# A change to a kernel

A Trainium2 kernel in raw Bass. Each change is traced through the code before it is run; then its result is given, and at the end why.

## The inputs

From the reference program:

~~~python
kernel_name = 'mk_decoder_postln_d1_seqx_r8_5a9664'
~~~

The reference program's inputs, by name, type and shape:

~~~text
x: float32 [64, 64, 128]
ctx_1024: float32 [64, 64, 128]
L0_attn_mask: bool [4, 256]
L0_attn_W_qk: float32 [128, 1024]
L0_attn_W_v: float32 [128, 128]
L0_attn_W_out: float32 [128, 128]
L0_attn_b_out: float32 [128]
L0_attn_conv: float32 [8, 21]
L0_xattn_w_igate: float32 [4, 384]
L0_xattn_b_igate: float32 [4]
L0_xattn_w_fgate: float32 [4, 384]
L0_xattn_b_fgate: float32 [4]
L0_xattn_ln_weight: float32 [128]
L0_ffn_shared_up: float32 [1, 128, 512]
L0_ffn_shared_down: float32 [1, 512, 128]
L0_ffn_routed_up: float32 [8, 128, 512]
L0_ffn_routed_down: float32 [8, 512, 128]
L0_ffn_router_w: float32 [128, 8]
~~~

## The kernel

This version passes the check below. Parts that the changes do not touch are left out, as marked.

~~~python
import concourse.bass as bass
from concourse import mybir
from contextlib import ExitStack
F32 = mybir.dt.float32
F32R = mybir.dt.float32r
BF16 = mybir.dt.bfloat16
I32 = mybir.dt.int32
ALU = mybir.AluOpType
ACT = mybir.ActivationFunctionType
AX = mybir.AxisListType
P = 128
B, S, D = 64, 64, 128
NT = B * S // P
GT = 4
NG = NT // GT
W = GT * P
H, DQ = 8, 64
DV = D // H
MAXPOS = 10
NH, DH = 4, 32
# ... lines 21 to 32 stand in the diff
    def __call__(self, ins):
        self.n += 1
        ins.then_inc(self.sem, 1)
        self.eng.wait_ge(self.sem, self.base + self.n)
    def start(self, base):
        self.base, self.n = base, 0
def pause(eng, sem, value, passed):
    eng.wait_ge(sem, value)
    eng.sem_inc(passed, 1)
def spread(ap, shape):
    return ap.unsqueeze(len(shape) - 1).broadcast_to(shape)
def decoder_layer(nc, x, ctx_in, w_qk, w_v, w_out, b_out, conv, w_ig, b_ig, w_fg, b_fg, ln_w,
                  sh_up, sh_down, ro_up, ro_down, router_w, out):
    es = ExitStack()
    def sb(name, shape, dt=F32):
        return es.enter_context(nc.sbuf_tensor(name, shape, dt))
    def sem(name):
        return es.enter_context(nc.semaphore(name))
    bank = [es.enter_context(nc.psum_tensor(f"bank{n}", [P, 512], F32)) for n in range(8)]
    x_tok = x.rearrange("(t a) s d -> (a s) t d", a=2)
# ... lines 53 to 61 stand in the diff
    sup = sb("sup", [P, FF])
    sdn = sb("sdn", [P, FC, D])
    ident = sb("ident", [P, P])
    identb = sb("identb", [P, P], BF16)
    onesb = sb("onesb", [P, P], BF16)
    trib = sb("trib", [P, P], BF16)
# ... lines 68 to 84 left out
    bf = sb("bf", [GR, 1])
    lnw = sb("lnw", [P, D])
# ... lines 87 to 93 stand in the diff
    negmax = sb("negmax", [P, GT, H])
    probT = sb("probT", [P, GT * P])
# ... lines 96 to 99 left out
    res = sb("res", [P, GT, D])
# ... lines 101 to 104 left out
    cs = sb("cs", [P, GT, D])
# ... lines 106 to 108 left out
    qblk = [sb(f"qblk{n}", [P, 2 * GT, NH, S]) for n in range(2)]
# ... lines 110 to 127 left out
    nrm = sb("nrm", [P, GT, NH])
    hst = sb("hst", [P, GT * NH, DH])
# ... lines 130 to 173 stand in the diff
    y0, y1, fin = (a[:, :].rearrange("p (t d) -> p t d", d=D) for a in (wup, wdn, x2T))
# ... lines 175 to 185 stand in the diff
    ld_xr = [sem(f"ld_xr{n}") for n in range(NX)]
    sc_y = [sem(f"sc_y{n}") for n in range(4)]
# ... lines 188 to 197 stand in the diff
        sp.dma_start(wqk, w_qk).then_inc(s["ld_wqk"], 16)
        sp.dma_start(xs[:, :, :], x_tok[:, 0:GT, :]).then_inc(s["xs_ok"], 16)
        sp.dma_start(cin[:, :], conv).then_inc(s["ld_conv"], 16)
        sp.dma_start(gw[0:NH, :], w_ig).then_inc(s["ld_gw"], 16)
        sp.dma_start(gw[NH:2 * NH, :], w_fg).then_inc(s["ld_gw"], 16)
# ... lines 203 to 210 left out
        for a in range(2):
            src = bass.AP(tensor=conv_pad.tensor, offset=S - 1, ap=[[P - 1, S], [S * P, H], [1, S]])
            sp.dma_start(bias[a * S:(a + 1) * S, :, :], src).then_inc(s["ld_bias"], 16)
        sp.dma_start(tok[:, :, :], x_tok).then_inc(s["ld_tok"], 16)
        with sp.Fori(1, NG) as g:
            sp.wait_ge(s["xT_ps"], g)
# ... lines 217 to 254 stand in the diff
            for n in range(NX):
                sp.wait_ge(sc_y[n % 4], 16 * (2 * i - 1 + n // 4))
                load_slots(i * NX + n, n)
        for n in range(4):
            sp.wait_ge(sc_y[n], 16 * SLOT_TILES // 4)
        def final(g, n, first=False):
# ... lines 261 to 271 left out
    def _(pool):
        st = Steps(pool, s["const_p"])
# ... lines 274 to 280 left out
        st(pool.affine_select(out=ident[:, :], in_=ident[:, :], compare_op=ALU.not_equal, fill=1.0,
                              base=0, pattern=[[-1, P]], channel_multiplier=1))
# ... lines 283 to 289 left out
        st(pool.affine_select(out=trib[:, :], in_=trib[:, :], compare_op=ALU.is_gt, fill=0.0, base=0,
                              pattern=[[1, P]], channel_multiplier=-1))
# ... lines 292 to 299 left out
        st(pool.memset(nhot[:, :], -1.0))
        st(pool.affine_select(out=nhot[:, :], in_=nhot[:, :], compare_op=ALU.is_equal, fill=0.0,
# ... lines 302 to 309 stand in the diff
        pool.wait_ge(s["ld_tok"], 16)
        pool.wait_ge(s["ld_attn"], 16 * 3)
        def bias_in(n):
            half = tok[:, n * NT // 2:(n + 1) * NT // 2, :]
            pool.tensor_tensor(half, half, bout[:, :].unsqueeze(1).broadcast_to([P, NT // 2, D]), ALU.add)\
                .then_inc(s["tokb_ok"], 1)
# ... lines 316 to 318 left out
        with pool.Fori(1, NG // 2) as i:
# ... lines 320 to 326 stand in the diff
                c = slice(n * GR // 2, (n + 1) * GR // 2)
                pool.tensor_tensor(rh[q][0:GR, :, :, :].rearrange("r j h s -> r (j h) s")[:, c, :],
                                   spread(nhot[:, c], [GR, GR // 2, S]),
                                   amax[:, :].unsqueeze(1).broadcast_to([GR, GR // 2, S]), ALU.mult).then_inc(s["rh_ok"], 1)
        def weighted(g):
            pool.wait_ge(s["h_ok"], g + 1)
# ... lines 333 to 352 stand in the diff
                pool.indirect_dma_start(routed, bass.IndirectOffsetOnAxis(ap=xr[n][:, :].bitcast(I32)[:, DEST:DEST + 1], axis=0),
                                        yr[n % 4][:, :], None).then_inc(sc_y[n % 4], 16)
        def presum(g, n, i):
            pool.wait_ge(ld_y0[n], 16 * (i + 1))
            pool.tensor_tensor(y0[:, g4(g * GT), :], y0[:, g4(g * GT), :], tok[:, g4(g * GT), :], ALU.add)\
                .then_inc(s["presum_ok"], 1)
# ... lines 359 to 362 left out
    def _(act):
# ... lines 364 to 397 left out
        def group_a(g, q, more, first=False):
# ... lines 399 to 452 left out
        with act.Fori(0, (NG - 2) // 2) as i:
            for n in range(2):
                group_a(2 * i + 1 + n, 1 - n, True)
# ... lines 456 to 466 stand in the diff
            act.wait_ge(s["cT_ps"], g + 1)
            act.activation(cT[q][:, :], bank[1][:, :], ACT.Copy).then_inc(s["cT_ok"], 1)
# ... lines 469 to 496 left out
        def decays(g, k):
            act.wait_ge(s["dd_ps"], GT * g + k + 1)
            act.activation(decay[:, k % 2, :], bank[3 + k % 2][:, 256:512], ACT.Exp).then_inc(s["decay_ok"], 1)
# ... lines 500 to 502 left out
        def rsqrt_h(g):
# ... lines 504 to 518 stand in the diff
            decays(g, 2)
            if after:
                front_values(g + 1, 1 - q)
# ... lines 522 to 534 stand in the diff
        front_values(0, 0)
# ... lines 536 to 563 stand in the diff
        with act.Fori(0, SLOT_TILES // 2) as i:
# ... lines 565 to 567 left out
        def last_a(g, n, i, first=False):
# ... lines 569 to 595 left out
    def _(pe):
        mm = pe.matmul
# ... lines 598 to 671 left out
        def group_a(g, q, more, first=False):
# ... lines 673 to 722 left out
        out_turn(NG - 1, GT - 1)
# ... lines 724 to 735 stand in the diff
                m = pe.transpose(bank[1][:, k * P:(k + 1) * P], cs[:, k, :], ident[:, :])
            m.then_inc(s["cT_ps"], 1)
# ... lines 738 to 755 stand in the diff
            m.then_inc(s["fl_ps"], 1)
        def qk(g, q, k, first):
            t = GT * g + k
            if not (first and k < 2):
                pe.wait_ge(s["c_ok"], t - 1)
            if k == 0:
                pe.wait_ge(s["qblk_ok"], NH * g + NH)
                pe.wait_ge(s["al_ok"], g + 1)
            if k in (0, 2):
                pe.wait_ge(s["rh_ok"], 2 * g + 1 + k // 2)
            bk = bank[3 + k % 2]
            for a in range(2):
                mm(bk[a * S:(a + 1) * S, 0:256], cT[q][:, k * P + a * S:k * P + a * S + S],
                   qblk[q][:, 2 * k + a, :, :], start=True, stop=True)
            for a in range(2):
                mm(bk[a * S:(a + 1) * S, 256:512], al[q][:, :], rh[q][:, 2 * k + a, :, :],
                   start=True, stop=False, skip_group_check=True)
            mm(bk[:, 256:512], identb[:, :], causal[:, :], start=False, stop=True,
               skip_group_check=True).then_inc(s["dd_ps"], 1)
        def av(g, q, k, first):
# ... lines 776 to 780 left out
            for h in range(NH):
                for a in range(2):
                    r = slice(a * S, (a + 1) * S)
                    c = (k % 2) * 132 + h * 33
                    m = mm(bank[5 + k // 2][r, c:c + 33], cmat[r, k % 2, h * S:(h + 1) * S],
# ... lines 786 to 819 stand in the diff
            av(g, q, 2, first)
        pe.wait_ge(s["const_p"], N_CONST)
        pe.wait_ge(s["gw_ok"], 1)
# ... lines 823 to 881 stand in the diff
            pe.wait_ge(ld_xr[n % NX], 16 * (i + 1))
            if not (isinstance(t, int) and t < 2):
                pe.wait_ge(s["xrT_ok"], t - 1)
            pe.transpose(bank[n % 2][:, 0:P], xr[n % NX][:, 0:D], ident[:, :]).then_inc(s["xr_ps"], 1)
# ... lines 886 to 918 left out
    def _(dve):
# ... lines 920 to 926 stand in the diff
        nn = 2 * MAXPOS + 1
        dve.tensor_copy(cpad[:, lo:lo + nn], cin[:, :]).then_inc(s["cpad_ok"], 1)
        dve.tensor_copy(cpad[:, 0:lo], cin[:, 0:1].broadcast_to([H, lo])).then_inc(s["cpad_ok"], 1)
        dve.tensor_copy(cpad[:, lo + nn:P], cin[:, nn - 1:nn].broadcast_to([H, P - lo - nn])).then_inc(s["cpad_ok"], 1)
# ... lines 931 to 936 left out
        for a in range(2):
            dve.wait_ge(s["pw_ok"], a + 1)
            stt(pairw_lo[:, a:H:2, :], bank[2 + a][:, :].rearrange("p (a b) -> p a b", a=4), DQ ** -0.5,
                pairw_hi[:, a:H:2, :], ALU.mult, ALU.subtract).then_inc(s["pwlo_ok"], 1)
# ... lines 941 to 944 left out
        st(dve.memset(one_s[:, :], 1.0))
# ... lines 946 to 953 stand in the diff
        dve.wait_ge(s["ld_small"], 16 * 4)
        st(tsc(lnw[:, :], lnw[:, :], 1.0, None, ALU.add))
# ... lines 956 to 965 left out
        def layernorm(g, mv_sem, rstd_sem, src, dst, done):
            dve.wait_ge(rstd_sem, g + 1)
            for k in range(GT):
                tsc(dst[:, k, :], src[:, k, :], mv[:, k, 0:1], rstd[:, k:k + 1],
                    ALU.subtract, ALU.mult).then_inc(done, 1)
# ... lines 971 to 991 left out
        ast = Steps(dve, s["asteps"])
# ... lines 993 to 996 left out
        def group_a(g, first, more=True):
# ... lines 998 to 1023 left out
        bst = Steps(dve, s["bsteps"])
# ... lines 1025 to 1043 left out
        def cell(g, q, j):
# ... lines 1045 to 1050 left out
            bst(tsc(nv, nv, 1e-6, None, ALU.add))
            bst(dve.reciprocal(nv, nv))
            m = tt(hst[:, 8 * j:8 * j + 8, :], u[:, :, 0:DH], spread(nv, [P, 8, DH]), ALU.mult)
# ... lines 1054 to 1061 stand in the diff
            tt(hst[:, :, :], hst[:, :, :], spread(hmu[:, :], [P, GT * NH, DH]), ALU.subtract).then_inc(s["h_ok"], 1)
        def variance(g):
            dve.wait_ge(s["hsq_ok"], g + 1)
            dve.tensor_reduce(hva[:, :], hsq[:, :, :], AX.X, ALU.add).then_inc(s["hva_ok"], 1)
        def residual_b(g):
# ... lines 1067 to 1071 left out
            tt(res[:, :, :], h3, tok[:, g4(g * GT), :], ALU.add).then_inc(s["res1_ok"], 1)
            dve.wait_ge(s["res1_ok"], g + 1)
            for k in range(GT):
                m = dve.bn_stats(stats[:, k, :], res[:, k, :])
            m.then_inc(s["lnd_ok"], 1)
# ... lines 1077 to 1183 stand in the diff
        def w_out(t, n):
            e = dve.value_load(texpi[0:1, bass.ds(t, 1)], min_val=0, max_val=E - 1)
            if not (isinstance(t, int) and t < 2):
                pause(dve, s["up_ps"], t - 1, s["passed_dve"])
            dve.tensor_copy(wst[:, n % 2, :], wup[:, bass.ds(e * FF, FF)]).then_inc(s["wst_ok"], 1)
        def y_out(t, n, times):
# ... lines 1190 to 1192 left out
            tsc(yr[n % 4][:, :], bank[6 + n % 2][:, 0:D], xr[n % NX][:, GATE:GATE + 1], None,
                ALU.mult).then_inc(s["y_ok"], 1)
        def step(t, n, i):
# ... lines 1196 to 1198 left out
                x_out(t, n)
# ... lines 1200 to 1206 stand in the diff
            for n in range(NX):
                step(i * NX + n, n, i)
# ... lines 1209 to 1256 left out
~~~

## The check

Each version is built for the chip and then run in the instruction-level simulator with its race detector on. The run must end, and the outputs must be finite and agree with the reference within bounds. A version can fail by a data race, a semaphore race, a deadlock, NaN or inf, wrong values, a read of memory that it has not written, or a refusal by the build. The simulator fills memory that was never written with NaN and refuses most reads of bytes that still belong to an earlier tile.

## Change 1, to the kernel above

~~~diff
--- before.py
+++ after.py
@@ -21,12 +21,15 @@
 FF, E = 512, 8
 FC = FF // P
 SLOT_TILES = 2 * NT + E
-ROW = D + 4
+ROW = D + 2
 GATE, DEST = D, D + 1
 DUMP = 9
+REG = B * S + P
+NR = NG // 2
+RT = 2 * GT
 BIG = 1e30
 LN_EPS = 1e-5
-N_CONST, N_TABLES = 14, 18
+N_CONST, N_TABLES = 14, 20
 class Steps:
     def __init__(self, eng, sem):
         self.eng, self.sem, self.base, self.n = eng, sem, 0, 0
@@ -53,9 +56,10 @@
     ctx_tok = ctx_in.rearrange("(t a) s d -> (a s) t d", a=2)
     out_tok = out.rearrange("(t a) s d -> (a s) t d", a=2)
     conv_pad = nc.dram_tensor("conv_pad", (H, S, P), F32, kind="Internal").ap()
-    slots = nc.dram_tensor("slots", (SLOT_TILES * P, ROW), F32, kind="Internal").ap()
+    slots = nc.dram_tensor("slots", (E * REG + SLOT_TILES * P, ROW), F32, kind="Internal").ap()
     routed = nc.dram_tensor("routed", (2 * B * S + DUMP * P, D), F32, kind="Internal").ap()
-    tok = sb("tok", [P, NT, D])
+    tkr = sb("tkr", [P, NT, ROW])
+    tok = tkr[:, :, 0:D]
     x2T = sb("x2T", [P, NT * P])
     wup = sb("wup", [P, E * FF])
     wdn = sb("wdn", [P, E * FC * D])
@@ -87,7 +91,9 @@
     rw = sb("rw", [P, E])
     xs = sb("xs", [P, GT, D])
     xT = sb("xT", [P, W])
-    z = sb("z", [P, H, W])
+    zbuf = sb("zbuf", [P, max(H * W, NT * ROW)])
+    z = zbuf[:, 0:H * W].rearrange("p (h w) -> p h w", h=H)
+    tk1 = zbuf[:, 0:NT * ROW].rearrange("p (t r) -> p t r", r=ROW)
     prob = sb("prob", [P, GT, H * S])
     wqk = prob[:, 0:2, :].rearrange("p a b -> p (a b)")
     wqkT = prob[:, 2:4, :].rearrange("p a (b c) -> p (a b) c", c=P)
@@ -130,44 +136,48 @@
     hmu = sb("hmu", [P, GT * NH])
     hsq = sb("hsq", [P, GT * NH, DH])
     hlw = sb("hlw", [P, GT * NH, DH])
-    x2s = sb("x2s", [P, GT, D])
     hva = sb("hva", [P, GT * NH])
     hln = sb("hln", [P, GT * NH])
     hrs = sb("hrs", [P, GT * NH])
     mvf = [sb(f"mvf{n}", [P, GT, 2]) for n in range(4)]
     rstdf = [sb(f"rstdf{n}", [P, GT]) for n in range(4)]
     shift = [sb(f"shift{n}", [P, GT]) for n in range(4)]
-    lg = sb("lg", [P, NT, E])
-    m8 = sb("m8", [P, NT])
-    cand = sb("cand", [P, NT, E])
-    hot = [sb(f"hot{k}", [P, NT, E]) for k in range(2)]
-    hotb = sb("hotb", [P, NT, E], BF16)
-    gate = [sb(f"gate{k}", [P, NT]) for k in range(2)]
+    lg = sb("lg", [P, RT, E])
+    m8 = sb("m8", [P, RT])
+    cand = sb("cand", [P, RT, E])
+    hot = sb("hot", [P, 2, RT, E])
+    hotb = sb("hotb", [P, RT, E], BF16)
+    psum_e = sb("psum_e", [P, RT])
+    p2nd = sb("p2nd", [P, RT])
     io_e = sb("io_e", [P, E])
-    io_128 = sb("io_128", [P, NT])
+    io_128 = sb("io_128", [1, NT])
     io_tau = sb("io_tau", [1, SLOT_TILES])
-    tote = sb("tote", [P, E, NT])
-    cume = sb("cume", [P, E, NT])
-    segm = sb("segm", [P, E, NT])
-    one8 = sb("one8", [P, E])
-    ntile = sb("ntile", [P, E])
-    ctile = sb("ctile", [P, E])
-    gt = sb("gt", [P, E, NT])
-    sl = sb("sl", [P, NT, E])
-    slot = [sb(f"slot{k}", [P, NT], I32) for k in range(2)]
-    slotf = sb("slotf", [P, NT])
-    dest = sb("dest", [P, 2, NT], I32)
+    io_reg = sb("io_reg", [1, E])
+    rk = sb("rk", [P, 2, RT, E])
+    ext = sb("ext", [P, E, RT + 1])
+    cume = sb("cume", [P, E, RT + 1])
+    segm = sb("segm", [P, E, RT + 1])
+    sl = sb("sl", [P, RT, E])
+    sel = sb("sel", [P, 2, RT, E])
+    slotf = sb("slotf", [P, 2, RT])
+    slot = sb("slot", [P, 2, NT], I32)
+    one8 = sb("one8", [1, E])
+    cnt = sb("cnt", [1, E])
+    padi = sb("padi", [1, E], I32)
+    gt = sb("gt", [1, E, NT])
+    ntile = sb("ntile", [1, E])
+    ctile = sb("ctile", [1, E])
+    skip = sb("skip", [1, E])
     tcmp = sb("tcmp", [1, SLOT_TILES, E])
     texp = sb("texp", [1, SLOT_TILES])
     texpi = sb("texpi", [1, SLOT_TILES], I32)
+    toff = sb("toff", [1, SLOT_TILES])
+    toffi = sb("toffi", [1, SLOT_TILES], I32)
     prefill = x2T[:, 0:DUMP * ROW].rearrange("p (b r) -> p b r", r=ROW)
-    stg = [sb(f"stg{n}", [P, ROW]) for n in range(4)]
-    idx = [sb(f"idx{n}", [P, 1], I32) for n in range(4)]
-    shT = z[:, :, :].rearrange("p (a c) w -> p a c w", a=2)
+    shT = [qblk[a][:, :, :, :].rearrange("p n h s -> p (n h s)").rearrange("p (c w) -> p c w", w=W) for a in range(2)]
     NX = 8
-    qflat = qblk[0][:, :, :, :].rearrange("p n h s -> p (n h s)")
-    xr = [qflat[:, n * ROW:(n + 1) * ROW] for n in range(NX)]
-    yr = [qflat[:, NX * ROW + n * D:NX * ROW + (n + 1) * D] for n in range(4)]
+    xr = [zbuf[:, n * ROW:(n + 1) * ROW] for n in range(NX)]
+    yr = [zbuf[:, NX * ROW + n * D:NX * ROW + (n + 1) * D] for n in range(4)]
     xrT = cT[0][:, 0:2 * P].rearrange("p (a d) -> p a d", a=2)
     wst = prob[:, 0:2, :]
     hT = prob[:, 2:4, :]
@@ -175,11 +185,11 @@
     names = """ld_tok ld_wqk ld_conv ld_bias ld_attn ld_small ld_gw ld_wup ld_wdn ld_sh st_cpad cpad_ok
     const_p const_v wqkT_ps wqkT_ok pw_ps pw_ok gwT_ps gw_ok vsteps xs_ok xT_ps xT_ok xhi_ok xlo_ok
     pwlo_ok z_ps z_ok s_ps v_ps v_ok logit_ok exp_ok pT_ps pT_ok av_ps o_ok oT_ps oT_ok pr_ps
-    res_ok stat_ok mv_ok lnv_ok rstd_ok x1_ok asteps xs1_ok cs_ok x1T_ps x1T_ok cT_ps cT_ok g_ps
+    res_ok stat_ok mv_ok lnv_ok rstd_ok x1_ok asteps cs_ok x1T_ps x1T_ok cT_ps cT_ok g_ps
     fpre_ok ipre_ok fabs_ok fexp_ok flog_ok igsteps al_ok rh_ok mrow_ok emx_ok floor_ok qblk_ok
     vals_ok dd_ps decay_ok c_ok u_ps h_ok hsq_ok hva_ok hn_ok hln_ok hrs_ok res1_ok mv1_ok lnv1_ok
-    rstd1_ok x2_ok bsteps x2T_ps x2Ts_ok lg_ps lg_ok lmax_ok lexp_ok tokb_ok lnd_ok fl_ps hlw_ok
-    tk_ok x2e_ok presum_ok shift_ok rsteps hotb_ok rank_ps texp_ok stage_ok scat0 scat1 scat2 scat3
+    rstd1_ok x2_ok bsteps x2T_ps lg_ps lg_ok lmax_ok lexp_ok tokb_ok lnd_ok fl_ps hlw_ok
+    tk_ok x2e_ok presum_ok shift_ok rsteps hotb_ok rank_ps rk_ok slot_ok cnt_ok toff_ok st_pad iota_ok
     pre_ok shu_ps sh_ok shd_ps base_ok xr_ps xrT_ok up_ps wst_ok hT_ok y_ps y_ok passed_pool
     passed_dve passed_act passed_pe mv2_ok lnv2_ok rstd2_ok fin_ok st_out""".split()
     s = {n: sem(n) for n in names}
@@ -188,10 +198,11 @@
     NY = 4
     ld_y0 = [sem(f"ld_y0_{n}") for n in range(NY)]
     ld_y1 = [sem(f"ld_y1_{n}") for n in range(NY)]
-    scat = [s[f"scat{n}"] for n in range(4)]
+    scat = [sem(f"scat{n}") for n in range(NR)]
     st_o = [sem(f"st_o{n}") for n in range(NY)]
     def g4(t):
         return bass.ds(t, GT)
+    RANKED = [2 * r + 2 for r in range(NR)]
     block = es.enter_context(nc.Block())
     @block.sync
     def _(sp):
@@ -217,38 +228,44 @@
             sp.dma_start(xs[:, :, :], x_tok[:, g4(g * GT), :]).then_inc(s["xs_ok"], 16)
         sp.wait_ge(s["pre_ok"], 1)
         for n in range(SLOT_TILES // DUMP):
-            sp.dma_start(slots[n * DUMP * P:(n + 1) * DUMP * P, :].rearrange("(b p) r -> p b r", p=P),
-                         prefill[:, :, :]).then_inc(s["st_out"], 16)
+            rows = slice(E * REG + n * DUMP * P, E * REG + (n + 1) * DUMP * P)
+            sp.dma_start(slots[rows, :].rearrange("(b p) r -> p b r", p=P), prefill[:, :, :]).then_inc(s["st_out"], 16)
         sp.dma_start(sup[:, :], sh_up[0]).then_inc(s["ld_sh"], 16)
         sp.dma_start(sdn[:, :, :], sh_down[0].rearrange("(c p) h -> p c h", p=P)).then_inc(s["ld_sh"], 16)
         sp.dma_start(wup[:, :].rearrange("p (e f) -> p e f", e=E), ro_up.rearrange("e h f -> h e f")).then_inc(s["ld_wup"], 16)
         sp.dma_start(wdn[:, :].rearrange("p (e c h) -> p e c h", e=E, c=FC),
                      ro_down.rearrange("e (c p) h -> p e c h", p=P)).then_inc(s["ld_wdn"], 16)
-        def stage_b(g, first=False):
-            if not first:
-                sp.wait_ge(s["x1T_ps"], g)
-            sp.wait_ge(s["x1_ok"], GT * g + GT)
-            sp.dma_start(xs[:, :, :], tok[:, g4(g * GT), :]).then_inc(s["xs1_ok"], 16)
-            if not first:
+        def context(g):
+            if g > 0:
                 sp.wait_ge(s["cT_ps"], g)
                 sp.wait_ge(s["vals_ok"], g)
-            sp.dma_start(cs[:, :, :], ctx_tok[:, g4(g * GT), :]).then_inc(s["cs_ok"], 16)
-        def keep_x2(g):
+            sp.dma_start(cs[:, :, :], ctx_tok[:, g * GT:g * GT + GT, :]).then_inc(s["cs_ok"], 16)
+        def second_copy(g):
+            r = slice(g * GT, g * GT + GT)
             sp.wait_ge(s["x2_ok"], GT * g + GT)
-            sp.dma_start(tok[:, g4(g * GT), :], x2s[:, :, :]).then_inc(s["tk_ok"], 16)
-        sp.wait_ge(s["xT_ps"], NG)
-        stage_b(0, True)
-        stage_b(1)
-        stage_b(2)
-        with sp.Fori(3, NG) as g:
-            stage_b(g)
-            keep_x2(g - 3)
+            if g > 0:
+                sp.wait_ge(s["tk_ok"], 16 * g)
+            sp.dma_start(tk1[:, r, 0:D], tok[:, r, :]).then_inc(s["tk_ok"], 16)
+        context(0)
+        context(1)
+        context(2)
+        sp.wait_ge(s["iota_ok"], 1)
+        for g in range(3, NG):
+            context(g)
+            second_copy(g - 3)
         for g in range(NG - 3, NG):
-            keep_x2(g)
-        for n in range(4):
-            sp.wait_ge(scat[n], 16 * 2 * NT // 4)
+            second_copy(g)
+        sp.wait_ge(s["cnt_ok"], 1)
+        for e in range(E):
+            row = sp.value_load(padi[0:1, e:e + 1], min_val=0, max_val=E * REG - P)
+            sp.dma_start(slots[bass.ds(row, P), :], slots[E * REG + e * P:E * REG + e * P + P, :]).then_inc(s["st_pad"], 16)
+        sp.wait_ge(s["toff_ok"], 1)
+        sp.wait_ge(s["st_pad"], 16 * E)
+        for b in range(NR):
+            sp.wait_ge(scat[b], 16 * 2 * RT)
         def load_slots(t, n):
-            sp.dma_start(xr[n][:, :], slots[bass.ds(t * P, P), :]).then_inc(ld_xr[n], 16)
+            row = sp.value_load(toffi[0:1, bass.ds(t, 1)], min_val=0, max_val=E * REG + (SLOT_TILES - 1) * P)
+            sp.dma_start(xr[n][:, :], slots[bass.ds(row, P), :]).then_inc(ld_xr[n], 16)
         for n in range(NX):
             load_slots(n, n)
         with sp.Fori(1, SLOT_TILES // NX) as i:
@@ -302,8 +319,10 @@
                               base=0, pattern=[[1, GR]], channel_multiplier=-1))
         st(pool.iota(io_e[:, :], [[-1, E]], base=E, channel_multiplier=0, allow_small_or_imprecise_dtypes=True))
         st(pool.iota(io_128[:, :], [[P, NT]], base=0, channel_multiplier=0, allow_small_or_imprecise_dtypes=True))
+        st(pool.iota(io_reg[:, :], [[REG, E]], base=0, channel_multiplier=0, allow_small_or_imprecise_dtypes=True))
         st(pool.iota(io_tau[:, :], [[1, SLOT_TILES]], base=0, channel_multiplier=0, allow_small_or_imprecise_dtypes=True))
-        st(pool.iota(dest[:, :, :], [[B * S, 2], [P, NT]], base=0, channel_multiplier=1))
+        st(pool.iota(ext[:, :, 0], [[REG, E]], base=0, channel_multiplier=0, allow_small_or_imprecise_dtypes=True))
+        st(pool.iota(tkr[:, :, :].bitcast(I32)[:, :, DEST], [[P, NT]], base=0, channel_multiplier=1))
         st(pool.memset(prefill[:, :, :], 0.0))
         pool.iota(prefill[:, :, :].bitcast(I32)[:, :, DEST], [[P, DUMP]], base=2 * B * S,
                   channel_multiplier=1).then_inc(s["pre_ok"], 1)
@@ -320,7 +339,7 @@
             for n in range(2):
                 x_lo(2 * i + n, n)
         def maxima(g, q):
-            if not (isinstance(g, int) and g < 2):
+            if g >= 2:
                 pool.wait_ge(s["dd_ps"], GT * (g - 1))
             pool.wait_ge(s["mrow_ok"], g + 1)
             for n in range(2):
@@ -333,20 +352,25 @@
             pool.tensor_tensor(hlw[:, :, :].rearrange("p (k h) d -> p k (h d)", k=GT),
                                hst[:, :, :].rearrange("p (k h) d -> p k (h d)", k=GT),
                                lnw[:, :].unsqueeze(1).broadcast_to([P, GT, D]), ALU.mult).then_inc(s["hlw_ok"], 1)
+        def scatter(g):
+            pool.wait_ge(s["slot_ok"], g // 2 + 1)
+            pool.wait_ge(s["tk_ok"], 16 * (g + 1))
+            for t in range(g * GT, g * GT + GT):
+                for k, rows in enumerate((tkr, tk1)):
+                    pool.indirect_dma_start(slots, bass.IndirectOffsetOnAxis(ap=slot[:, k, t:t + 1], axis=0),
+                                            rows[:, t, :], None).then_inc(scat[g // 2], 16)
+        pool.wait_ge(s["s_ps"], NT)
+        pool.iota(tk1[:, :, :].bitcast(I32)[:, :, DEST], [[P, NT]], base=B * S, channel_multiplier=1).then_inc(s["iota_ok"], 1)
+        pool.wait_ge(s["iota_ok"], 1)
         maxima(0, 0)
-        maxima(1, 1)
-        with pool.Fori(0, (NG - 2) // 2) as i:
-            for n in range(2):
-                weighted(2 * i + n)
-                maxima(2 * i + 2 + n, n)
-        weighted(NG - 2)
-        weighted(NG - 1)
-        pool.wait_ge(s["st_out"], 16 * (SLOT_TILES // DUMP))
-        with pool.Fori(0, NT // 2) as i:
-            for n in range(4):
-                pause(pool, s["stage_ok"], 4 * i + n + 1, s["passed_pool"])
-                pool.indirect_dma_start(slots, bass.IndirectOffsetOnAxis(ap=idx[n][:, 0:1], axis=0),
-                                        stg[n][:, :], None).then_inc(scat[n], 16)
+        for g in range(NG):
+            if g + 1 < NG:
+                maxima(g + 1, (g + 1) % 2)
+            if g >= 4:
+                scatter(g - 4)
+            weighted(g)
+        for g in range(NG - 4, NG):
+            scatter(g)
         with pool.Fori(0, SLOT_TILES // NX) as i:
             for n in range(NX):
                 pause(pool, s["y_ok"], NX * i + n + 1, s["passed_pool"])
@@ -456,11 +480,12 @@
         group_a(NG - 1, 1, False)
         oT_evac(NG - 1, GT - 1)
         rsqrt_a(NG - 1)
-        def x2_evac(g):
+        def x2_keep(g):
             act.wait_ge(s["x2T_ps"], g + 1)
-            act.activation(xT[:, :], bank[2][:, :], ACT.Copy).then_inc(s["x2Ts_ok"], 1)
-        def x2_keep(g):
-            act.activation(x2T[:, bass.ds(g * W, W)], bank[2][:, :], ACT.Copy).then_inc(s["x2e_ok"], 1)
+            act.activation(x2T[:, g * W:(g + 1) * W], bank[2][:, :], ACT.Copy).then_inc(s["x2e_ok"], 1)
+        def probabilities(r):
+            act.wait_ge(s["lmax_ok"], r + 1)
+            act.activation(lg[:, :, :], lg[:, :, :], ACT.Exp).then_inc(s["lexp_ok"], 1)
         def front_turn(g, q):
             act.wait_ge(s["x1T_ps"], g + 1)
             act.activation(x1T[:, :], bank[0][:, :], ACT.Copy).then_inc(s["x1T_ok"], 1)
@@ -504,15 +529,16 @@
             rsqrt(s["hva_ok"], g + 1, hva[:, :], hln[:, :], s["hln_ok"], hrs[:, :], s["hrs_ok"], g + 1, scale=1.0 / DH)
         def rsqrt_x(g):
             rsqrt(s["mv1_ok"], GT * g + GT, mv[:, :, 1], lnv[:, :], s["lnv1_ok"], rstd[:, :], s["rstd1_ok"], g + 1)
-        def group_b(g, q, before, after, late=True):
+        def group_b(g):
+            q, before, after = g % 2, g > 0, g + 1 < NG
             if after:
                 front_turn(g + 1, 1 - q)
             decays(g, 0)
             if before:
                 squares(g - 1)
             decays(g, 1)
-            if late:
-                x2_evac(g - 2)
+            if g >= 2:
+                x2_keep(g - 2)
             if after:
                 front_gates(g + 1)
                 front_queries(g + 1, 1 - q)
@@ -522,13 +548,13 @@
             decays(g, 3)
             if before:
                 rsqrt_h(g - 1)
-            if late:
-                x2_keep(g - 2)
             if after:
                 front_emx(g + 1)
                 front_floor(g + 1, 1 - q)
             if before:
                 rsqrt_x(g - 1)
+            if g >= 3 and g % 2 == 1:
+                probabilities((g - 3) // 2)
         act.wait_ge(s["st_out"], 16 * (SLOT_TILES // DUMP))
         front_turn(0, 0)
         front_queries(0, 0)
@@ -536,28 +562,22 @@
         front_gates(0)
         front_emx(0)
         front_floor(0, 0)
-        group_b(0, 0, False, True, False)
-        group_b(1, 1, True, True, False)
-        with act.Fori(0, (NG - 4) // 2) as i:
-            for n in range(2):
-                group_b(2 * i + 2 + n, n, True, True)
-        group_b(NG - 2, 0, True, True)
-        group_b(NG - 1, 1, True, False)
+        for g in range(NG):
+            group_b(g)
         squares(NG - 1)
+        x2_keep(NG - 2)
         rsqrt_h(NG - 1)
-        x2_evac(NG - 2)
-        x2_keep(NG - 2)
         rsqrt_x(NG - 1)
-        x2_evac(NG - 1)
+        def shared_gelu(g):
+            for c in range(FC):
+                act.wait_ge(s["shu_ps"], FC * g + c + 1)
+                act.activation(shT[g % 2][:, c, :], bank[c % 2][:, :], ACT.Gelu).then_inc(s["sh_ok"], 1)
+        shared_gelu(0)
         x2_keep(NG - 1)
-        act.wait_ge(s["lmax_ok"], 1)
-        act.activation(lg[:, :, :], lg[:, :, :], ACT.Exp).then_inc(s["lexp_ok"], 1)
-        with act.Fori(0, NG // 2) as i:
-            for a in range(2):
-                g = 2 * i + a
-                for c in range(FC):
-                    act.wait_ge(s["shu_ps"], FC * g + c + 1)
-                    act.activation(shT[:, a, c, :], bank[c % 2][:, :], ACT.Gelu).then_inc(s["sh_ok"], 1)
+        shared_gelu(1)
+        probabilities(NR - 1)
+        for g in range(2, NG):
+            shared_gelu(g)
         def gelu(t, n):
             act.wait_ge(s["up_ps"], t + 1)
             act.activation(hT[:, n % 2, :], bank[2 + n % 2][:, :], ACT.Gelu).then_inc(s["hT_ok"], 1)
@@ -724,12 +744,12 @@
         proj(NG - 1, GT - 1)
         pe.wait_ge(s["res_ok"], NT + GT)
         def front_turn(g):
-            pe.wait_ge(s["xs1_ok"], 16 * (g + 1))
-            if not (isinstance(g, int) and g == 0):
+            if g > 0:
                 pe.wait_ge(s["qblk_ok"], NH * g)
                 pe.wait_ge(s["cT_ok"], g)
+            pe.wait_ge(s["x1_ok"], GT * g + GT)
             for k in range(GT):
-                m = pe.transpose(bank[0][:, k * P:(k + 1) * P], xs[:, k, :], ident[:, :])
+                m = pe.transpose(bank[0][:, k * P:(k + 1) * P], tok[:, g * GT + k, :], ident[:, :])
             m.then_inc(s["x1T_ps"], 1)
             pe.wait_ge(s["cs_ok"], 16 * (g + 1))
             for k in range(GT):
@@ -738,18 +758,14 @@
         def front_gates(g, q):
             pe.wait_ge(s["x1T_ok"], g + 1)
             pe.wait_ge(s["cT_ok"], g + 1)
-            if not (isinstance(g, int) and g == 0):
+            if g > 0:
                 pe.wait_ge(s["floor_ok"], 2 * g)
-            if not (isinstance(g, int) and g < 4):
-                pe.wait_ge(s["lg_ok"], g - 3)
             for j in range(2 * GT):
                 for n, src in enumerate((x1T, cT[q])):
                     m = mm(bank[7][0:2 * GR, 0:S], wg[n][:, j, :], src[:, j * S:(j + 1) * S],
                            start=(j == 0 and n == 0), stop=(j == 2 * GT - 1 and n == 1))
             m.then_inc(s["g_ps"], 1)
         def front_floor(g):
-            if not (isinstance(g, int) and g < 3):
-                pe.wait_ge(s["lg_ok"], g - 2)
             pause(pe, s["emx_ok"], g + 1, s["passed_pe"])
             for a in range(2):
                 m = mm(bank[7][a * S:(a + 1) * S, S:S + GR], emx[:, :], ident[0:GR, 0:GR], start=True, stop=True)
@@ -786,34 +802,43 @@
                            vals[q][r, k, h, :], start=True, stop=True)
             m.then_inc(s["u_ps"], 1)
         def x2_turn(g):
-            if not (isinstance(g, int) and g == 0):
-                pe.wait_ge(s["x2e_ok"], g)
             pe.wait_ge(s["x2_ok"], GT * g + GT)
+            if g > 0:
+                pe.wait_ge(s["lg_ok"], g)
+            if g >= 2:
+                pe.wait_ge(s["rk_ok"], min(g // 2, NR - 2) if g < NG - 1 else NR - 1)
             for k in range(GT):
-                m = pe.transpose(bank[2][:, k * P:(k + 1) * P], x2s[:, k, :], ident[:, :])
+                m = pe.transpose(bank[2][:, k * P:(k + 1) * P], tok[:, g * GT + k, :], ident[:, :])
             m.then_inc(s["x2T_ps"], 1)
         def router(g):
-            pe.wait_ge(s["x2Ts_ok"], g + 1)
-            pe.wait_ge(s["ipre_ok"], min(g + 4, NG) if isinstance(g, int) else g + 4)
-            pe.wait_ge(s["floor_ok"], 2 * min(g + 3, NG) if isinstance(g, int) else 2 * (g + 3))
+            pe.wait_ge(s["x2e_ok"], g + 1)
             for k in range(GT):
-                m = mm(bank[7][:, 64 + k * E:64 + (k + 1) * E], xT[:, k * P:(k + 1) * P], rw[:, :], start=True, stop=True)
+                m = mm(bank[2][:, k * E:(k + 1) * E], x2T[:, g * W + k * P:g * W + (k + 1) * P], rw[:, :], start=True, stop=True)
             m.then_inc(s["lg_ps"], 1)
-        def group_b(g, q, after, first=False, late=True):
+        def ranks(r):
+            pe.wait_ge(s["hotb_ok"], r + 1)
+            pe.wait_ge(s["lg_ok"], RANKED[r])
+            hb = hotb[:, :, :].rearrange("p t e -> p (t e)")
+            mm(bank[2][:, 0:RT * E], trib[:, :], hb, start=True, stop=True)
+            mm(bank[2][:, RT * E:2 * RT * E], onesb[:, :], hb, start=True, stop=True).then_inc(s["rank_ps"], 1)
+        def group_b(g):
+            q, after, first = g % 2, g + 1 < NG, g == 0
             if after:
                 front_turn(g + 1)
             qk(g, q, 0, first)
             qk(g, q, 1, first)
             if after:
                 front_gates(g + 1, 1 - q)
-            if late:
-                x2_turn(g - 2)
+            if g >= 4 and g % 2 == 0:
+                ranks((g - 4) // 2)
             av(g, q, 0, first)
             av(g, q, 1, first)
+            if g >= 2:
+                x2_turn(g - 2)
             qk(g, q, 2, first)
-            if late:
+            qk(g, q, 3, first)
+            if g >= 2:
                 router(g - 2)
-            qk(g, q, 3, first)
             av(g, q, 3, first)
             if after:
                 front_floor(g + 1)
@@ -823,59 +848,43 @@
         front_turn(0)
         front_gates(0, 0)
         front_floor(0)
-        group_b(0, 0, True, True, False)
-        group_b(1, 1, True, False, False)
-        for n in range(2):
-            group_b(2 + n, n, True)
-        with pe.Fori(1, (NG - 4) // 2) as i:
-            for n in range(2):
-                group_b(2 * i + 2 + n, n, True)
-        group_b(NG - 2, 0, True)
-        group_b(NG - 1, 1, False)
-        x2_turn(NG - 2)
-        router(NG - 2)
-        pe.wait_ge(s["x2e_ok"], NG - 1)
-        x2_turn(NG - 1)
-        pe.wait_ge(s["lg_ok"], NG - 1)
-        router(NG - 1)
-        pe.wait_ge(s["lg_ok"], NG)
-        pe.wait_ge(s["x2e_ok"], NG)
-        def ranks():
-            pe.wait_ge(s["hotb_ok"], 1)
-            hb = hotb[:, :, :].rearrange("p t e -> p (t e)")
-            mm(bank[6][:, 0:256], trib[:, :], hb, start=True, stop=True)
-            mm(bank[6][:, 256:512], onesb[:, :], hb, start=True, stop=True).then_inc(s["rank_ps"], 1)
-        pe.wait_ge(s["ld_sh"], 32)
-        def sh_up_mm(g, first=False):
+        for g in range(NG):
+            group_b(g)
+        def sh_up_mm(g):
             for c in range(FC):
-                if not (first and c < 2):
+                if FC * g + c >= 2:
                     pe.wait_ge(s["sh_ok"], FC * g + c - 1)
-                mm(bank[c % 2][:, :], sup[:, c * P:(c + 1) * P], x2T[:, bass.ds(g * W, W)],
+                mm(bank[c % 2][:, :], sup[:, c * P:(c + 1) * P], x2T[:, g * W:(g + 1) * W],
                    start=True, stop=True).then_inc(s["shu_ps"], 1)
-        def sh_down_mm(g, a, first=False):
+        def sh_down_mm(g):
             pe.wait_ge(s["sh_ok"], FC * g + FC)
-            if not first:
-                pe.wait_ge(s["base_ok"], g)
+            if g >= 2:
+                pe.wait_ge(s["base_ok"], g - 1)
             for k in range(GT):
                 for c in range(FC):
-                    m = mm(bank[4 + a][:, k * D:(k + 1) * D], shT[:, a, c, k * P:(k + 1) * P], sdn[:, c, :],
+                    m = mm(bank[4 + g % 2][:, k * D:(k + 1) * D], shT[g % 2][:, c, k * P:(k + 1) * P], sdn[:, c, :],
                            start=(c == 0), stop=(c == FC - 1))
             m.then_inc(s["shd_ps"], 1)
-        sh_up_mm(0, True)
-        ranks()
+        x2_turn(NG - 2)
+        pe.wait_ge(s["ld_sh"], 32)
+        sh_up_mm(0)
+        router(NG - 2)
+        ranks(NR - 2)
+        sh_down_mm(0)
+        x2_turn(NG - 1)
         sh_up_mm(1)
-        sh_down_mm(0, 0, True)
-        with pe.Fori(1, NG // 2) as i:
-            sh_up_mm(2 * i)
-            sh_down_mm(2 * i - 1, 1)
-            sh_up_mm(2 * i + 1)
-            sh_down_mm(2 * i, 0)
-        sh_down_mm(NG - 1, 1)
-        pe.wait_ge(s["base_ok"], NG + 1)
-        pe.wait_ge(s["texp_ok"], 1)
+        router(NG - 1)
+        sh_down_mm(1)
+        sh_up_mm(2)
+        ranks(NR - 1)
+        sh_down_mm(2)
+        for g in range(3, NG):
+            sh_up_mm(g)
+            sh_down_mm(g)
+        pe.wait_ge(s["base_ok"], NG)
+        pe.wait_ge(s["toff_ok"], 1)
         pe.wait_ge(s["ld_wup"], 16)
         pe.wait_ge(s["ld_wdn"], 16)
-        pe.wait_ge(s["rsteps"], 1)
         def expert(t):
             return pe.value_load(texpi[0:1, bass.ds(t, 1)], min_val=0, max_val=E - 1)
         def turn(t, n, i):
@@ -920,7 +929,6 @@
         tt, tsc, stt = dve.tensor_tensor, dve.tensor_scalar, dve.scalar_tensor_tensor
         dve.sem_inc(s["res_ok"], GT)
         dve.sem_inc(s["pT_ok"], 1)
-        dve.sem_inc(s["base_ok"], 1)
         st = Steps(dve, s["vsteps"])
         dve.wait_ge(s["ld_conv"], 16)
         lo = S - 1 - MAXPOS
@@ -946,8 +954,6 @@
         st(dve.memset(zero_s[:, :], 0.0))
         st(dve.memset(segm[:, :, :], 1.0))
         st(dve.memset(segm[:, :, 0], 0.0))
-        for n in range(4):
-            st(dve.memset(stg[n][:, :], 0.0))
         for n in range(2):
             st(dve.memset(wg[n][:, :, :], 0.0))
         dve.sem_inc(s["const_v"], 1)
@@ -1054,8 +1060,10 @@
             if j == 1:
                 bst(m)
         def logits_out(g):
+            if g >= 2 and g % 2 == 0:
+                dve.wait_ge(s["hotb_ok"], g // 2)
             pause(dve, s["lg_ps"], g + 1, s["passed_dve"])
-            dve.tensor_copy(lg[:, g4(g * GT), :], bank[7][:, 64:64 + GT * E].rearrange("p (k e) -> p k e", k=GT)).then_inc(s["lg_ok"], 1)
+            dve.tensor_copy(lg[:, (g % 2) * GT:(g % 2) * GT + GT, :], bank[2][:, 0:GT * E].rearrange("p (k e) -> p k e", k=GT)).then_inc(s["lg_ok"], 1)
         def centre(g):
             bst(dve.tensor_reduce(hmu[:, :], hst[:, :, :], AX.X, ALU.add))
             bst(tsc(hmu[:, :], hmu[:, :], 1.0 / DH, None, ALU.mult))
@@ -1077,107 +1085,121 @@
             pause(dve, s["lnd_ok"], g + 1, s["passed_dve"])
             for k in range(GT):
                 dve.bn_aggr(mv[:, k, :], stats[:, k, :]).then_inc(s["mv1_ok"], 1)
-        def x2_out(g, first=False):
-            if not first:
-                dve.wait_ge(s["x2T_ps"], g)
-                dve.wait_ge(s["tk_ok"], 16 * g)
-            layernorm(g, s["mv1_ok"], s["rstd1_ok"], res, x2s, s["x2_ok"])
-        def group_b(g, q, before, after, second=False):
+        def x2_out(g):
+            layernorm(g, s["mv1_ok"], s["rstd1_ok"], res, tok[:, g * GT:g * GT + GT, :], s["x2_ok"])
+        r = Steps(dve, s["rsteps"])
+        full = [P, RT, E]
+        first_expert = io_e[:, :].unsqueeze(1).broadcast_to(full)
+        def route_logits(b):
+            dve.wait_ge(s["lg_ok"], 2 * b + 2)
+            r(dve.tensor_reduce(m8[:, :], lg[:, :, :], AX.X, ALU.max))
+            tt(lg[:, :, :], lg[:, :, :], spread(m8[:, :], full), ALU.subtract).then_inc(s["lmax_ok"], 1)
+        def route_choice(b):
+            dve.wait_ge(s["lexp_ok"], b + 1)
+            if b > 0:
+                dve.wait_ge(s["rank_ps"], b)
+                dve.wait_ge(s["slot_ok"], b)
+            r(stt(cand[:, :, :], lg[:, :, :], 1.0, first_expert, ALU.is_equal, ALU.mult))
+            r(dve.tensor_reduce(m8[:, :], cand[:, :, :], AX.X, ALU.max))
+            r(tt(hot[:, 0, :, :], cand[:, :, :], spread(m8[:, :], full), ALU.is_equal))
+            r(dve.tensor_reduce(psum_e[:, :], lg[:, :, :], AX.X, ALU.add))
+            r(stt(lg[:, :, :], hot[:, 0, :, :], -2.0, lg[:, :, :], ALU.mult, ALU.add))
+            r(dve.tensor_reduce(p2nd[:, :], lg[:, :, :], AX.X, ALU.max))
+            r(tt(cand[:, :, :], lg[:, :, :], spread(p2nd[:, :], full), ALU.is_equal))
+            r(tt(cand[:, :, :], cand[:, :, :], first_expert, ALU.mult))
+            r(dve.tensor_reduce(m8[:, :], cand[:, :, :], AX.X, ALU.max))
+            r(tt(hot[:, 1, :, :], cand[:, :, :], spread(m8[:, :], full), ALU.is_equal))
+            tt(hotb[:, :, :], hot[:, 0, :, :], hot[:, 1, :, :], ALU.add).then_inc(s["hotb_ok"], 1)
+            c = slice(b * RT, b * RT + RT)
+            r(dve.reciprocal(tkr[:, c, GATE], psum_e[:, :]))
+            r(tt(tk1[:, c, GATE], p2nd[:, :], tkr[:, c, GATE], ALU.mult))
+        def rank_out(b):
+            dve.wait_ge(s["rank_ps"], b + 1)
+            dve.tensor_copy(rk[:, :, :, :].rearrange("p k t e -> p (k t e)"), bank[2][:, 0:2 * RT * E]).then_inc(s["rk_ok"], 1)
+        def route_slots(b):
+            dve.wait_ge(s["rk_ok"], b + 1)
+            fl = lambda a: a[:, :, :].rearrange("p e t -> p (e t)")
+            r(dve.tensor_copy(ext[:, :, 1:RT + 1], rk[:, 1, :, :].rearrange("p t e -> p e t")))
+            r(dve.tensor_tensor_scan(fl(cume), fl(segm), fl(ext), 0.0, ALU.mult, ALU.add))
+            r(dve.tensor_copy(ext[:, :, 0], cume[:, :, RT]))
+            r(tt(sl[:, :, :], rk[:, 0, :, :], cume[:, :, 0:RT].rearrange("p e t -> p t e"), ALU.add))
+            r(tt(sel[:, :, :, :], sl[:, :, :].unsqueeze(1).broadcast_to([P, 2, RT, E]), hot[:, :, :, :], ALU.mult))
+            r(dve.tensor_reduce(slotf[:, :, :], sel[:, :, :, :], AX.X, ALU.add))
+            dve.tensor_copy(slot[:, :, b * RT:b * RT + RT], slotf[:, :, :]).then_inc(s["slot_ok"], 1)
+        def slot_table():
+            dve.wait_ge(s["slot_ok"], NR)
+            last = cume[0:1, :, RT]
+            dve.tensor_copy(padi[:, :], last).then_inc(s["cnt_ok"], 1)
+            r(tt(cnt[:, :], last, io_reg[:, :], ALU.subtract))
+            r(tt(gt[:, :, :], spread(cnt[:, :], [1, E, NT]), io_128[:, :].unsqueeze(1).broadcast_to([1, E, NT]), ALU.is_gt))
+            r(dve.tensor_reduce(ntile[:, :], gt[:, :, :], AX.X, ALU.add))
+            r(dve.tensor_tensor_scan(ctile[:, :], one8[:, :], ntile[:, :], 0.0, ALU.mult, ALU.add))
+            r(tsc(skip[:, :], ntile[:, :], -float(P), float(REG), ALU.mult, ALU.add))
+            tiles = [1, SLOT_TILES, E]
+            r(tt(tcmp[:, :, :], ctile[:, :].unsqueeze(1).broadcast_to(tiles), spread(io_tau[:, :], tiles), ALU.is_le))
+            r(dve.tensor_reduce(texp[:, :], tcmp[:, :, :], AX.X, ALU.add))
+            r(tsc(texp[:, :], texp[:, :], float(E - 1), None, ALU.min))
+            r(dve.tensor_copy(texpi[:, :], texp[:, :]))
+            r(tt(tcmp[:, :, :], tcmp[:, :, :], skip[:, :].unsqueeze(1).broadcast_to(tiles), ALU.mult))
+            r(dve.tensor_reduce(toff[:, :], tcmp[:, :, :], AX.X, ALU.add))
+            r(stt(toff[:, :], io_tau[:, :], float(P), toff[:, :], ALU.mult, ALU.add))
+            dve.tensor_copy(toffi[:, :], toff[:, :]).then_inc(s["toff_ok"], 1)
+        def base(g):
+            dve.wait_ge(s["shd_ps"], g + 1)
+            dve.wait_ge(scat[g // 2], 16 * 2 * RT)
+            dve.wait_ge(s["tk_ok"], 16 * (g + 1))
+            tg = tok[:, g * GT:g * GT + GT, :]
+            stt(tg, tg, 2.0, bank[4 + g % 2][:, :].rearrange("p (k d) -> p k d", k=GT),
+                ALU.mult, ALU.add).then_inc(s["base_ok"], 1)
+        def group_b(g):
+            q, before, after = g % 2, g > 0, g + 1 < NG
             bst.start(g * B_STEPS)
             score(g, 0)
             score(g, 1)
+            if g >= 4 and g % 2 == 0:
+                rank_out((g - 4) // 2)
             if after:
                 front(g + 1, 1 - q)
-            if before and not second:
-                logits_out(g - 2)
             if before:
                 variance(g - 1)
+            if g >= 4 and g % 2 == 0:
+                route_slots((g - 4) // 2)
             score(g, 2)
             score(g, 3)
             if before:
                 residual_b(g - 1)
+            if g >= 2:
+                logits_out(g - 2)
+            if g >= 3 and g % 2 == 1:
+                route_logits((g - 3) // 2)
             cell(g, q, 0)
             cell(g, q, 1)
             centre(g)
             if before:
-                x2_out(g - 1, second)
+                x2_out(g - 1)
+            if g >= 3 and g % 2 == 1:
+                route_choice((g - 3) // 2)
             assert bst.n == B_STEPS, bst.n
+        dve.wait_ge(s["const_p"], N_TABLES)
         front(0, 0)
-        group_b(0, 0, False, True)
-        group_b(1, 1, True, True, True)
-        with dve.Fori(0, (NG - 4) // 2) as i:
-            for n in range(2):
-                group_b(2 * i + 2 + n, n, True, True)
-        group_b(NG - 2, 0, True, True)
-        group_b(NG - 1, 1, True, False)
+        for g in range(NG):
+            group_b(g)
         variance(NG - 1)
         residual_b(NG - 1)
         logits_out(NG - 2)
         x2_out(NG - 1)
+        rank_out(NR - 2)
+        route_slots(NR - 2)
+        base(0)
         logits_out(NG - 1)
-        r = Steps(dve, s["rsteps"])
-        dve.wait_ge(s["const_p"], N_TABLES)
-        dve.wait_ge(s["lg_ok"], NG)
-        full = [P, NT, E]
-        r(dve.tensor_reduce(m8[:, :], lg[:, :, :], AX.X, ALU.max))
-        tt(lg[:, :, :], lg[:, :, :], spread(m8[:, :], full), ALU.subtract).then_inc(s["lmax_ok"], 1)
-        dve.wait_ge(s["lexp_ok"], 1)
-        first_expert = io_e[:, :].unsqueeze(1).broadcast_to(full)
-        r(stt(cand[:, :, :], lg[:, :, :], 1.0, first_expert, ALU.is_equal, ALU.mult))
-        for k in range(2):
-            if k == 1:
-                r(dve.tensor_reduce(gate[1][:, :], lg[:, :, :], AX.X, ALU.max))
-                r(tt(cand[:, :, :], lg[:, :, :], spread(gate[1][:, :], full), ALU.is_equal))
-                r(tt(cand[:, :, :], cand[:, :, :], first_expert, ALU.mult))
-            r(dve.tensor_reduce(m8[:, :], cand[:, :, :], AX.X, ALU.max))
-            r(tt(hot[k][:, :, :], cand[:, :, :], spread(m8[:, :], full), ALU.is_equal))
-            if k == 0:
-                r(dve.tensor_reduce(gate[0][:, :], lg[:, :, :], AX.X, ALU.add))
-                r(stt(lg[:, :, :], hot[0][:, :, :], -2.0, lg[:, :, :], ALU.mult, ALU.add))
-        tt(hotb[:, :, :], hot[0][:, :, :], hot[1][:, :, :], ALU.add).then_inc(s["hotb_ok"], 1)
-        r(dve.reciprocal(gate[0][:, :], gate[0][:, :]))
-        r(tt(gate[1][:, :], gate[1][:, :], gate[0][:, :], ALU.mult))
-        dve.wait_ge(s["rank_ps"], 1)
-        r(dve.tensor_copy(tote[:, :, :], bank[6][:, 256:512].rearrange("p (t e) -> p e t", e=E)))
-        fl = lambda a: a[:, :, :].rearrange("p e t -> p (e t)")
-        r(dve.tensor_tensor_scan(fl(cume), fl(segm), fl(tote), 0.0, ALU.mult, ALU.add))
-        r(tt(gt[:, :, :], spread(cume[:, :, NT - 1], [P, E, NT]), io_128[:, :].unsqueeze(1).broadcast_to([P, E, NT]), ALU.is_gt))
-        r(dve.tensor_reduce(ntile[:, :], gt[:, :, :], AX.X, ALU.add))
-        r(dve.tensor_tensor_scan(ctile[:, :], one8[:, :], ntile[:, :], 0.0, ALU.mult, ALU.add))
-        r(tt(cume[:, :, :], cume[:, :, :], tote[:, :, :], ALU.subtract))
-        r(tt(sl[:, :, :], bank[6][:, 0:256].rearrange("p (t e) -> p t e", e=E), cume[:, :, :].rearrange("p e t -> p t e"), ALU.add))
-        r(tt(ntile[:, :], ctile[:, :], ntile[:, :], ALU.subtract))
-        r(stt(sl[:, :, :], ntile[:, :].unsqueeze(1).broadcast_to(full), float(P), sl[:, :, :], ALU.mult, ALU.add))
-        for k in range(2):
-            r(tt(cand[:, :, :], sl[:, :, :], hot[k][:, :, :], ALU.mult))
-            r(dve.tensor_reduce(slotf[:, :], cand[:, :, :], AX.X, ALU.add))
-            r(dve.tensor_copy(slot[k][:, :], slotf[:, :]))
-        def stage(i, n, t, k, first):
-            if not first:
-                pause(dve, scat[n], 16 * i, s["passed_dve"])
-            dve.tensor_copy(stg[n][:, 0:D], tok[:, t, :])
-            dve.tensor_copy(stg[n][:, GATE:GATE + 1], gate[k][:, bass.ds(t, 1)])
-            dve.tensor_copy(stg[n][:, :].bitcast(I32)[:, DEST:DEST + 1], dest[:, k, bass.ds(t, 1)])
-            dve.tensor_copy(idx[n][:, :], slot[k][:, bass.ds(t, 1)]).then_inc(s["stage_ok"], 1)
-        def two_groups(i, first):
-            for a in range(2):
-                g = 2 * i + a
-                for n in range(2 * GT):
-                    stage(2 * g + n // 4, n % 4, g * GT + n // 2, n % 2, first and a == 0 and n < 4)
-                dve.wait_ge(s["shd_ps"], g + 1)
-                dve.wait_ge(s["stage_ok"], 2 * GT * (g + 1))
-                tg = tok[:, g4(g * GT), :]
-                stt(tg, tg, 2.0, bank[4 + a][:, :].rearrange("p (k d) -> p k d", k=GT),
-                    ALU.mult, ALU.add).then_inc(s["base_ok"], 1)
-        dve.wait_ge(s["tk_ok"], 16 * NG)
-        two_groups(0, True)
-        with dve.Fori(1, NG // 2) as i:
-            two_groups(i, False)
-        r(tt(tcmp[:, :, :], ctile[0:1, :].unsqueeze(1).broadcast_to([1, SLOT_TILES, E]),
-             spread(io_tau[:, :], [1, SLOT_TILES, E]), ALU.is_le))
-        r(dve.tensor_reduce(texp[:, :], tcmp[:, :, :], AX.X, ALU.add))
-        r(tsc(texp[:, :], texp[:, :], float(E - 1), None, ALU.min))
-        dve.tensor_copy(texpi[:, :], texp[:, :]).then_inc(s["texp_ok"], 1)
+        route_logits(NR - 1)
+        route_choice(NR - 1)
+        base(1)
+        rank_out(NR - 1)
+        route_slots(NR - 1)
+        slot_table()
+        for g in range(2, NG):
+            base(g)
         def x_out(t, n):
             dve.wait_ge(s["xr_ps"], t + 1)
             dve.tensor_copy(xrT[:, n % 2, :], bank[n % 2][:, 0:P]).then_inc(s["xrT_ok"], 1)
@@ -1200,7 +1222,7 @@
             if not known or (t >= 2 and t - 2 < SLOT_TILES):
                 y_out(t - 2, n - 2, (t - 2) // 4 if known else 2 * i + (n - 2) // 4)
         dve.wait_ge(s["ld_wup"], 16)
-        dve.wait_ge(s["texp_ok"], 1)
+        dve.wait_ge(s["toff_ok"], 1)
         for t in range(NX):
             step(t, t, 0)
         with dve.Fori(1, SLOT_TILES // NX) as i:
~~~

### Trace

1. The hunks in order.
- Constants: ROW 130, REG 4224, NR 4, RT 8, N_TABLES 20.
- DRAM: `slots` gains E*REG rows. `tok` becomes a view of `tkr`.
- SBUF: `zbuf` holds `z`, `tk1`, `xr` and `yr`. `x2s`, `stg` and `idx` go, routing buffers shrink to RT tiles, and `shT` moves to `qblk`.
- Semaphores: `xs1_ok`, `x2Ts_ok`, `texp_ok` and `stage_ok` go. `rk_ok`, `slot_ok`, `cnt_ok`, `toff_ok`, `st_pad` and `iota_ok` arrive, with NR `scat`. `RANKED` is new.
- SP: prefill of the tail, `context`, `second_copy`, pad copies, and row loads from `toffi`.
- Pool: new iotas, and `scatter(g)` during phase b.
- ACT: `x2_keep`, `probabilities(r)`, `shared_gelu`.
- PE: transposes from `tok`; logits and ranks both in bank 2; new tail.
- DVE: blockwise routing, `slot_table`, `base`, reordered tail.

2. Shapes. NT = 32 and NG = 8. `z` needs 8*512 = 4096 floats and `tk1` needs 32*130 = 4160, so `zbuf` holds 4160. `xr` and `yr` end at 8*130 + 4*128 = 1552. Each `qblk` has 8*4*64 = 2048 floats, equal to FC*W. `x2s` leaves and most routing buffers shrink, so a space sum is not needed. These close.

3. N_TABLES: the pool gains `io_reg`, `ext` and `tkr` steps and loses `dest`, so 18 + 3 - 1 = 20. DVE waits `const_p` for `N_TABLES` before its first front, which covers `ext[:, :, 0]`.

4. Slot arithmetic. `ext[:, :, 0]` starts at e*4224. `segm` is 0 at column 0, so each scan segment starts there, and `cume[:, :, 0:RT]` is the exclusive base. Column RT carries into the next block. For tiles past the total, toff = tau*128 + 8*4224 - total*128, which lands in the prefilled tail. The largest row is 33792 + 71*128 = 42880, and 128 more gives 43008, the size of `slots`. A pad starts at most at 7*4224 + 4096 = 33664, the stated maximum. In bounds.

5. Does `tk1` overwrite `z` while scores still read it? The pool waits `pool.wait_ge(s["s_ps"], NT)` before the iota, and SP waits `iota_ok` before its copies. The DVE gate writes come in phase b, after PE has finished phase a. `xr` loads come after `sp.wait_ge(scat[b], 16 * 2 * RT)`: per block 2 groups * 4 tiles * 2 copies = 16 scatters, 256. Closed.

6. Can pad copies collide with scatters or read unfinished prefill? Pads write rows from the count upward, while scatters write rows below it. The prefill is covered because ACT waits `st_out` before `front_turn(0, 0)`, and `cnt_ok` depends on that chain. Closed.

7. `x2_out` now writes `tok` in place. `x2_out(g)` follows `residual_b(g)`, which waits `res1_ok`, and PE transposed x1 of g long before, since the heads depend on it. `second_copy(g)` waits `x2_ok` 4g+4; `base(g)` waits both `tk_ok` and `scat[g // 2]` before changing `tok`. Closed.

8. `shT[0]` reuses `qblk[0]`: `shared_gelu(0)` waits `shu_ps`, raised by PE after `group_b(7)`; the Trainium skill's TensorE page says matmuls start and complete in program order. `sh_down_mm(g)` stands before `sh_up_mm(g+2)`, so the reuse of `shT[g % 2]` is ordered too.

9. Deadlock around group 4: PE runs qk(4,0), qk(4,1), gates(5), `ranks(0)`. It needs `hotb_ok` 1, raised at the end of DVE group 3. DVE `rank_out(0)` follows score(4,1). PE `x2_turn(2)` needs `rk_ok` min(1, 2) = 1, raised there, and `lg_ok` 2. ACT `x2_keep(2)` then runs. Pool `scatter(0)` needs `slot_ok` 1 from `route_slots(0)` in DVE group 4, before `weighted(4)`, which needs a later `h_ok`. No cycle shows in the printed lines.

10. Bank 2 now has three uses: transposes (512 columns), logits (columns 0 to 31), ranks (columns 0 to 127). First trip: at group 4 the last router before `ranks(0)` is router(1), in group 3. `RANKED[0]` = 2 means `lg_ok` 2, so logits_out(1) has read the bank. Middle trip: at group 6 the last router is router(3), and `RANKED[1]` = 4 covers it.

11. Tail trip, PE order: `x2_turn(NG - 2)` = 6, `sh_up_mm(0)`, `router(NG - 2)` = router(6), then `ranks(NR - 2)` = ranks(2). Router(6) writes columns 0 to 31 of bank 2 and raises `lg_ps` to 7. Is logits_out(6) finished before ranks(2) overwrites? ranks(2) waits `hotb_ok` 3 and `lg_ok` `RANKED[2]` = 2*2+2 = 6. `lg_ok` 6 is raised by logits_out(5), in DVE group 7; logits_out(6) raises 7.

12. Could `hotb_ok` 3 supply the order? It is raised by route_choice(2), at the end of DVE `group_b(7)`. DVE then runs variance(7), residual_b(7), and only then `logits_out(NG - 2)`, whose own waits are `hotb_ok` 3 and `lg_ps` 7. So `hotb_ok` 3 precedes the read, and gives no order after it. router(6) waits only `x2e_ok` 7, from ACT's x2_keep(6), which ACT reaches before rsqrt_h(7). Nothing between router(6) and ranks(2) waits for DVE's read.

13. The write `mm(bank[2][:, 0:RT * E], trib[:, :], hb, ...)` covers columns 0 to 63 on all partitions, and the read `bank[2][:, 0:GT * E]` covers columns 0 to 31. PE's write and DVE's read are unordered on the same bytes. The Trainium skill's PSUM page also states that two engines on one bank and quadrant at once collide, with no arbitration. If the ranks land first, group 6's logits become rank counts.

14. ranks(3) follows router(7) and waits `lg_ok` 8, so it is sound. x2_turn(7) waits `lg_ok` 7 and `rk_ok` 3, which comes after ranks(2), too late to help. Banks 4 and 5 under `sh_down_mm` are covered: x2_turn(6) waits `x2_ok` 28, after score(7,3), and x2_turn(7) waits `x2_ok` 32, after the cells of group 7. `base_ok` g-1 guards reuse of each bank.

15. Weighing: shapes, counts, bounds and the slot chain close, and no build refusal or cycle is visible. The only fault found is the missing order between logits_out(6) and ranks(2) in bank 2. It holds on every schedule, since no wait joins the two. The forecast is a data race; wrong routing values would be its later effect.

Verdict before the run: it fails with a data race (chance of passing: 4 in 100).

### Result

The version failed with a data race.

~~~text
PsumBankConflict: PSUM bank conflict (core 0): DVE READ(bank2) and the earlier PE WRITE(bank2) both use PSUM bank 2, partitions 0-31, and nothing orders them: the earlier instruction is PE instruction #1573 and engine DVE is only synchronized with PE instructions through #1571.
Prior Instruction I-3577 :  PE Matmult out=[dt.float32@bank2_set+64:[[512, 128], [1, 64]]] in=[dt.bfloat16@hotb_set:[[64, 128], [1, 64]], dt.bfloat16@onesb_set:[[128, 128], [1, 128]]] start_tensor_calc=True stop_tensor_calc=True tile_size=(128, 128) tile_position=(0, 0)  update:S[rank_ps]++1
Current Instruction I-5758 : DVE TensorCopy out=[dt.float32@lg_set:[[64, 128], [1, 32]]] in=[dt.float32@bank2_set:[[512, 128], [1, 32]]]  update:S[lg_ok]++1
~~~

## Trying a fix

Steps 11 to 13 found it. I-3577, PE #1573, is the `onesb` half of ranks(2), columns 64 to 127; I-5758 is logits_out(6), reading columns 0 to 31. Same bank suffices. DVE is synchronized only through #1571. `RANKED[2]` must be 7.

~~~diff
--- before.py
+++ after.py
@@ -203,5 +203,5 @@
     def g4(t):
         return bass.ds(t, GT)
-    RANKED = [2 * r + 2 for r in range(NR)]
+    RANKED = [2 * r + 2 for r in range(NR - 2)] + [NG - 1, NG]
     block = es.enter_context(nc.Block())
     @block.sync
~~~

The list becomes 2, 4, 7, 8, so every ranks call waits for the read after its last preceding router. No new cycle appears: logits_out(6) needs router(6), which PE issues before ranks(2), and `hotb_ok` 3, raised earlier by DVE itself. No count or space changes. The remaining risk is a second fault hidden by this one, in the tail, the pad copies or the reused buffers. Chance of passing: 77 in 100.

The patched version passed the check.

The patched version passed, so the run confirms that this one line clears the reported conflict and that no second fault shows in the check; it was not run on a chip. The patch cures the fault: `ranks(NR - 2)` now waits for the read it could overtake. The other three entries of `RANKED` keep their meaning, and no other printed line had to change for the pass.

## Why change 1 failed

The deciding rule is the PSUM bank conflict: PE writing and DVE reading the same bank in the same 32-partition quadrant need an order even where they share no bytes. "Same bank suffices" in the try leaves out the quadrant; here both accesses span all 128 partitions. A count raised before the read in DVE's program order, as `hotb_ok` 3 is, gives none. Before the change the ranks went to bank 6, the logits to bank 7, and PE waited `lg_ok` NG before `ranks()`.

A chip could go wrong too, if the two meet in time or the ranks land first: the Trainium skill's PSUM page says TensorE writing while VectorE reads one bank and quadrant raises an error and mostly gives the reader wrong data, and overwritten logits could misroute group 6. Not run.

The trace in hindsight. The forecast was right, and steps 11 to 13 decided it. Step 13 described the first rank matmul, while the message names the second, which shares the bank but no bytes with the copy. Step 4's "largest row" 42880 is only the bound stated in the load: 8192 routed rows fill at least 64 tiles, so by its own formula the largest row is at most 33792 + 7*128 = 34688, and its "In bounds" stands. Step 7's reliance on heads depending on x1, step 5's on phase a and step 9's on the front waits rest partly on left-out lines; the patched version passed with all of them as they were.

To carry over. When a quadrant of a PSUM bank gains a second use, check at each issue site, the tail included, that a wait, direct or through other waits, orders the last reader on another engine before the new write; a formula fitted to the steady loop can be short by one where the tail orders the calls differently.
